# A change to a kernel

A Trainium2 kernel in Tile. Each change is traced through the code before it is run; then its result is given, and at the end why.

## The inputs

The reference program's inputs, by name, type and shape:

~~~text
x: float32 [1, 4096, 512]
ctx_1024: float32 [1, 3202, 512]
itok_BxS2_4_31999: int32 [1, 3202]
ctxb_2048x64: float32 [1, 3202, 64]
L0_xattn_A: float32 [64, 64]
L0_xattn_Bmat: float32 [512, 64]
L0_xattn_Cmat: float32 [64, 512]
L0_xattn_W_in: float32 [512, 512]
L0_xattn_b_in: float32 [512]
L0_xattn_W_qkv: float32 [1536, 512]
L0_xattn_b_qkv: float32 [1536]
L0_xattn_W_o: float32 [512, 512]
L0_xattn_b_o: float32 [512]
L0_xattn_W_prog: float32 [512, 64]
L0_xattn_b_prog: float32 [512]
L0_xattn_g1: float32 [512]
L0_xattn_beta1: float32 [512]
L0_xattn_g2: float32 [512]
L0_xattn_beta2: float32 [512]
~~~

## The kernel

This version passes the check below.

~~~python
from contextlib import ExitStack
import concourse.bass as bass
import concourse.tile as tile
from concourse import mybir
from concourse.masks import make_identity
from concourse._compat import with_exitstack
F32 = mybir.dt.float32
BF16 = mybir.dt.bfloat16
I32 = mybir.dt.int32
AF = mybir.ActivationFunctionType
ALU = mybir.AluOpType
AX = mybir.AxisListType
PSUM = bass.MemoryType.PSUM
DRAM = bass.MemoryType.DRAM
T, S2, H, NH, HD, NS = 4096, 3202, 512, 8, 64, 64
P = 128
NC = H // P
CK = 124
NCH = -(-S2 // CK)
GC = 4
QB = 512
NQB = T // QB
NT = QB // P
MK = 458
NMK = -(-S2 // MK)
EPS = 1e-5
L = 16
WARM = 8
NCK = T // L // 2
TOL = 2.0**-21
def keys(c):
    return min(CK, S2 - c * CK)
@with_exitstack
def xattn_ssm_kernel(
    ctx: ExitStack,
    tc: tile.TileContext,
    x: bass.AP,
    ctx_in: bass.AP,
    ctxb: bass.AP,
    at: bass.AP,
    bmat: bass.AP,
    cmat: bass.AP,
    w_in: bass.AP,
    b_in: bass.AP,
    wqkv_t: bass.AP,
    b_qkv: bass.AP,
    wo_t: bass.AP,
    b_o: bass.AP,
    wprog_t: bass.AP,
    b_prog: bass.AP,
    g1: bass.AP,
    beta1: bass.AP,
    g2: bass.AP,
    beta2: bass.AP,
    out: bass.AP,
):
    nc = tc.nc
    dram = ctx.enter_context(tc.tile_pool(name="dram", bufs=1, space=DRAM))
    x1d = dram.tile([T, H], F32, name="x1d")
    const = ctx.enter_context(tc.tile_pool(name="const", bufs=1))
    u = const.tile([P, L, NCK], F32, name="u")
    ident = const.tile([P, P], F32, name="ident")
    make_identity(nc, ident)
    ident_b = const.tile([P, P], BF16, name="ident_b")
    nc.vector.tensor_copy(ident_b, ident)
    ones = const.tile([P, HD], F32, name="ones")
    nc.vector.memset(ones, 1.0)
    neg_half = const.tile([P, 1], F32, name="neg_half")
    nc.gpsimd.memset(neg_half, -0.5)
    negone = const.tile([P, P], BF16, name="negone")
    nc.vector.memset(negone, 0.0)
    nc.vector.memset(negone[0:3], -1.0)
    nc.vector.memset(negone[HD : HD + 3], -1.0)
    g1s = const.tile([P, NC], F32, name="g1s")
    be1s = const.tile([P, NC], F32, name="be1s")
    g2s = const.tile([P, NC], F32, name="g2s")
    be2s = const.tile([P, NC], F32, name="be2s")
    bqkv = const.tile([P, 3 * NC], F32, name="bqkv")
    for t, src in ((g1s, g1), (be1s, beta1), (g2s, g2), (be2s, beta2), (bqkv, b_qkv)):
        nc.sync.dma_start(t, src)
    wc = const.tile([P, NC, NS], F32, name="wc")
    bu = const.tile([P, 1], F32, name="bu")
    rowb = const.tile([P, H], F32, name="rowb")
    modb = const.tile([P, H], F32, name="modb")
    a_t = const.tile([P, P], F32, name="a_t")
    nc.vector.memset(a_t, 0.0)
    actx = ctx.enter_context(ExitStack())
    kv = actx.enter_context(tc.tile_pool(name="kv", bufs=1))
    kt = kv.tile([P, NC, S2], F32, name="kt")
    v = kv.tile([CK, NCH, H], F32, name="v")
    wq = kv.tile([P, NC, H], F32, name="wq")
    wo = kv.tile([P, NC, H], F32, name="wo")
    ln = actx.enter_context(tc.tile_pool(name="ln", bufs=2))
    def normalize(xt, n, name):
        st = ln.tile([P, nc.vector.BN_STATS_DIM], F32, tag="st", name=f"st_{name}")
        nc.vector.bn_stats(st[:n], xt[:n])
        mv = ln.tile([P, nc.vector.BN_AGGR_DIM], F32, tag="mv", name=f"mv_{name}")
        nc.vector.bn_aggr(mv[:n], st[:n])
        ve = ln.tile([P, 1], F32, tag="ve", name=f"ve_{name}")
        nc.gpsimd.tensor_scalar(ve[:n], mv[:n, 1:2], EPS, None, ALU.add)
        rstd = ln.tile([P, 1], F32, tag="rstd", name=f"rstd_{name}")
        nc.gpsimd.tensor_tensor(rstd[:n], ve[:n], neg_half[:n], ALU.pow)
        xh = ln.tile([P, H], F32, tag="xh", name=f"xh_{name}")
        nc.vector.tensor_scalar(
            xh[:n], xt[:n], mv[:n, 0:1], rstd[:n], ALU.subtract, ALU.mult
        )
        return xh
    def transposed(pool, tag, dst, xh, n, name, copy):
        tp = pool.tile([P, NC, P], F32, tag=tag, name=f"tp_{name}")
        for c in range(NC):
            nc.tensor.transpose(
                tp[:, c, :n], xh[:n, c * P : (c + 1) * P], ident[:n, :n]
            )
        copy(dst, tp[:, :, :n])
    prep = ExitStack()
    kps = prep.enter_context(tc.tile_pool(name="kps", bufs=2, space=PSUM))
    wp = prep.enter_context(tc.tile_pool(name="wkv", bufs=1))
    cin = prep.enter_context(tc.tile_pool(name="cin", bufs=3))
    ctp = prep.enter_context(tc.tile_pool(name="cT", bufs=2))
    wk = wp.tile([P, NC, H], F32, name="wk")
    wv = wp.tile([P, NC, H], F32, name="wv")
    wsrc = wqkv_t.rearrange("(c p) o -> p c o", p=P)
    nc.scalar.dma_start(wk, wsrc[:, :, H : 2 * H])
    nc.scalar.dma_start(wv, wsrc[:, :, 2 * H : 3 * H])
    nc.scalar.dma_start(wq, wsrc[:, :, 0:H])
    nc.scalar.dma_start(wo, wo_t.rearrange("(c p) o -> p c o", p=P))
    bias = const.tile([P, 3 * NC], F32, name="bias")
    for k, w in ((1, wk), (2, wv), (0, wq)):
        pb = kps.tile([P, 512], F32, tag="t", name=f"pb_{k}")
        for o in range(NC):
            for i in range(NC):
                nc.tensor.matmul(
                    pb[:, o : o + 1],
                    w[:, i, o * P : (o + 1) * P],
                    be1s[:, i : i + 1],
                    start=(i == 0),
                    stop=(i == NC - 1),
                )
        nc.vector.tensor_tensor(
            bias[:, k * NC : (k + 1) * NC],
            pb[:, :NC],
            bqkv[:, k * NC : (k + 1) * NC],
            ALU.add,
        )
        for i in range(NC):
            nc.vector.tensor_scalar(
                w[:, i, :], w[:, i, :], g1s[:, i : i + 1], None, ALU.mult
            )
    nc.vector.tensor_scalar(bias[:, :NC], bias[:, :NC], HD**-0.5, None, ALU.mult)
    for g in range(0, NCH, GC):
        chunks = range(g, min(g + GC, NCH))
        k0 = g * CK
        n_g = sum(keys(c) for c in chunks)
        ct = ctp.tile([P, NC, GC * CK], F32, tag="ct", name=f"ct_{g}")
        for c in chunks:
            n, o = keys(c), (c - g) * CK
            xt = cin.tile([CK, H], F32, tag="cx", name=f"cx_{c}")
            nc.sync.dma_start(xt[:n], ctx_in[c * CK : c * CK + n, :])
            xh = normalize(xt, n, f"c{c}")
            copy = nc.vector.tensor_copy if c % 2 else nc.scalar.copy
            transposed(kps, "t", ct[:, :, o : o + n], xh, n, f"c{c}", copy)
            pv = kps.tile([P, 512], F32, tag="v", name=f"pv_{c}")
            for i in range(NC):
                nc.tensor.matmul(
                    pv[:n, :H],
                    ct[:, i, o : o + n],
                    wv[:, i, :],
                    start=(i == 0),
                    stop=(i == NC - 1),
                )
            nc.scalar.copy(v[:n, c, :], pv[:n, :H])
        for hp in range(NC):
            pk = kps.tile([P, 512], F32, tag="k", name=f"pk_{g}_{hp}", bufs=3)
            for i in range(NC):
                nc.tensor.matmul(
                    pk[:, :n_g],
                    wk[:, i, hp * P : (hp + 1) * P],
                    ct[:, i, :n_g],
                    start=(i == 0),
                    stop=(i == NC - 1),
                )
            nc.scalar.activation(
                kt[:, hp, k0 : k0 + n_g],
                pk[:, :n_g],
                AF.Identity,
                bias=bias[:, NC + hp : NC + hp + 1],
            )
    prep.close()
    ps_s = actx.enter_context(tc.tile_pool(name="ps_s", bufs=2, space=PSUM))
    ps_x = actx.enter_context(tc.tile_pool(name="ps_x", bufs=1, space=PSUM))
    ps_o = actx.enter_context(tc.tile_pool(name="ps_o", bufs=1, space=PSUM))
    ps_m = actx.enter_context(tc.tile_pool(name="ps_m", bufs=1, space=PSUM))
    with tc.tile_pool(name="prep", bufs=1) as pp:
        for k in (0, NS):
            nc.scalar.dma_start(a_t[k : k + NS, k : k + NS], at)
        win = pp.tile([P, NC, H], F32, name="win")
        nc.scalar.dma_start(win, w_in.rearrange("(c p) i -> p c i", p=P))
        bm = pp.tile([P, NC, NS], F32, name="bm")
        nc.scalar.dma_start(bm, bmat.rearrange("(c p) s -> p c s", p=P))
        bi = pp.tile([P, NC], F32, name="bi")
        nc.scalar.dma_start(bi, b_in)
        pb = ps_o.tile([P, 512], F32, tag="o", name="pb")
        for c in range(NC):
            nc.tensor.matmul(
                pb[:NS, 0:1], bm[:, c, :], bi[:, c : c + 1], start=(c == 0), stop=False
            )
        for i in range(NC):
            pw = ps_m.tile([P, 512], F32, tag="m", name=f"pw_{i}")
            for c in range(NC):
                nc.tensor.matmul(
                    pw[:, :NS],
                    win[:, c, i * P : (i + 1) * P],
                    bm[:, c, :],
                    start=(c == 0),
                    stop=(c == NC - 1),
                )
            nc.vector.tensor_copy(wc[:, i, :], pw[:, :NS])
        for i in range(NC):
            nc.tensor.matmul(
                pb[:NS, 0:1], wc[:, i, :], be2s[:, i : i + 1], start=False, stop=(i == NC - 1)
            )
        for k in (0, NS):
            nc.vector.tensor_copy(bu[k : k + NS], pb[:NS, 0:1])
        for i in range(NC):
            nc.vector.tensor_scalar(
                wc[:, i, :], wc[:, i, :], g2s[:, i : i + 1], None, ALU.mult
            )
        nf = S2 // CK
        cb = pp.tile([CK, NCH, NS], F32, name="cb")
        nc.scalar.dma_start(
            cb[:, :nf, :], ctxb[: nf * CK, :].rearrange("(c p) d -> p c d", p=CK)
        )
        nc.scalar.dma_start(cb[: keys(nf), nf, :], ctxb[nf * CK :, :])
        wp_t = pp.tile([NS, H], F32, name="wp_t")
        nc.scalar.dma_start(wp_t, wprog_t)
        bp = pp.tile([1, 2, H], F32, name="bp")
        nc.scalar.dma_start(bp[:, 0, :], b_prog)
        nc.scalar.dma_start(bp[:, 1, :], b_o.rearrange("(a h) -> a h", a=1))
        pm = ps_m.tile([P, 512], F32, tag="m", name="pm")
        for c in range(NCH):
            n = keys(c)
            nc.tensor.matmul(
                pm[:NS, 0:1],
                cb[:n, c, :],
                ones[:n, 0:1],
                start=(c == 0),
                stop=(c == NCH - 1),
            )
        mean = pp.tile([NS, 1], F32, name="mean")
        nc.vector.tensor_scalar(mean, pm[:NS, 0:1], 1.0 / S2, None, ALU.mult)
        ones_row = pp.tile([1, P], F32, name="ones_row")
        nc.vector.memset(ones_row, 1.0)
        def rows(dst, k, name, terms):
            pr = ps_m.tile([P, 512], F32, tag="m", name=f"pr_{name}")
            for i, (left, right) in enumerate(terms):
                nc.tensor.matmul(
                    pr[0:1, :], left, right, start=(i == 0), stop=(i == len(terms) - 1)
                )
            row = pp.tile([1, H], F32, name=f"row_{name}")
            nc.vector.tensor_tensor(row, pr[0:1, :], bp[:, k, :], ALU.add)
            pmod = ps_m.tile([P, 512], F32, tag="m", name=f"pmod_{name}")
            nc.tensor.matmul(pmod, ones_row, row, start=True, stop=True)
            nc.vector.tensor_copy(dst, pmod)
        rows(modb, 0, "mod", [(mean, wp_t)])
        rows(
            rowb,
            1,
            "o",
            [
                (bias[:, 2 * NC + c : 2 * NC + c + 1], wo[:, c, :])
                for c in range(NC)
            ],
        )
    xp = actx.enter_context(tc.tile_pool(name="xp", bufs=2))
    xnp = actx.enter_context(tc.tile_pool(name="xnp", bufs=2))
    qp = actx.enter_context(tc.tile_pool(name="qp", bufs=6))
    pp_ = actx.enter_context(tc.tile_pool(name="pp", bufs=3))
    accp = actx.enter_context(tc.tile_pool(name="accp", bufs=2))
    op = actx.enter_context(tc.tile_pool(name="op", bufs=5))
    small = actx.enter_context(tc.tile_pool(name="small", bufs=2))
    parts = [kv.tile([P, NT, P], BF16, name=f"parts{i}") for i in range(2)]
    for t in parts:
        nc.vector.memset(t, 0.0)
    qt, shift, o_t = {}, {}, {}
    def queries(Q):
        xns = []
        for half in range(2):
            xn = xnp.tile([P, NC, QB // 2], F32, tag="xn", name=f"xn_{Q}_{half}")
            xns.append(xn)
            for t in range(NT // 2):
                r = Q * QB + half * QB // 2 + t * P
                xt = xp.tile([P, H], F32, tag="x", name=f"x_{r}", bufs=3)
                nc.sync.dma_start(xt, x[r : r + P, :])
                xh = normalize(xt, P, f"x{r}")
                yield
                transposed(
                    ps_m, "m", xn[:, :, t * P : (t + 1) * P], xh, P, f"x{r}",
                    nc.vector.tensor_copy,
                )
                yield
        for hp in range(NC):
            pq = ps_m.tile([P, 512], F32, tag="m", name=f"pq_{Q}_{hp}")
            for half in range(2):
                for i in range(NC):
                    nc.tensor.matmul(
                        pq[:, half * 256 : half * 256 + 256],
                        wq[:, i, hp * P : (hp + 1) * P],
                        xns[half][:, i, :],
                        start=(i == 0),
                        stop=(i == NC - 1),
                    )
            t = qp.tile([P, QB], F32, tag="q", name=f"q_{Q}_{hp}")
            nc.scalar.activation(
                t, pq, AF.Identity, bias=bias[:, hp : hp + 1], scale=HD**-0.5
            )
            qt[Q, hp] = t
            yield
    def maxima(Q, hp):
        q = qt[Q, hp]
        m = small.tile([P, NT, 2], F32, tag="m", name=f"m_{Q}_{hp}")
        for t in range(NT):
            mx = small.tile([P, 2, NMK], F32, tag="mx", name=f"mx_{Q}_{hp}_{t}")
            for j in range(NMK):
                k0 = j * MK
                n = min(MK, S2 - k0)
                s = ps_x.tile([P, 2, 512], F32, tag="x", name=f"s1_{Q}_{hp}_{t}_{j}")
                for a in range(2):
                    r = slice(a * HD, (a + 1) * HD)
                    nc.tensor.matmul(
                        s[:, a, :n],
                        q[r, t * P : (t + 1) * P],
                        kt[r, hp, k0 : k0 + n],
                        start=True,
                        stop=True,
                    )
                nc.vector.tensor_reduce(mx[:, :, j], s[:, :, :n], AX.X, ALU.max)
                if j < NMK - 1:
                    yield
            nc.vector.tensor_reduce(m[:, t, :], mx, AX.X, ALU.max)
            yield
        part = parts[(Q * NC + hp) % 2]
        for k in range(3):
            to = part.rearrange("p t (a k) -> p t a k", a=2)[:, :, :, k]
            nc.vector.tensor_copy(to, m)
            if k < 2:
                nc.vector.tensor_tensor(m, m, to, ALU.subtract)
        yield
        tp = ps_m.tile([P, QB], BF16, tag="m", name=f"tm_{Q}_{hp}")
        for t in range(NT):
            nc.tensor.transpose(tp[:, t * P : (t + 1) * P], part[:, t, :], ident_b)
        sh = small.tile([P, QB], BF16, tag="sh", name=f"sh_{Q}_{hp}")
        nc.vector.tensor_copy(sh, tp)
        shift[Q, hp] = sh
        yield
    def finish(Q, hp, po, acc):
        o = op.tile([P, QB], F32, tag="o", name=f"o_{Q}_{hp}")
        nc.scalar.copy(o, po)
        yield
        yield
        pd = ps_m.tile([P, QB], F32, tag="m", name=f"pd_{Q}_{hp}")
        for a in range(2):
            nc.tensor.matmul(
                pd[a * HD : (a + 1) * HD, :], ones[:CK], acc[:CK, a, :], start=True, stop=True
            )
        rd = op.tile([P, QB], F32, tag="rd", name=f"rd_{Q}_{hp}", bufs=1)
        for t in range(NT):
            nc.vector.reciprocal(
                rd[:, t * P : (t + 1) * P], pd[:, t * P : (t + 1) * P]
            )
            yield
        nc.vector.tensor_tensor(o, o, rd, ALU.mult)
        o_t[Q, hp] = o
        yield
    def project(Q):
        for t in range(NT):
            r = Q * QB + t * P
            xt = xp.tile([P, H], F32, tag="x", name=f"xr_{r}", bufs=3)
            nc.sync.dma_start(xt, x[r : r + P, :])
            nc.gpsimd.tensor_tensor(xt, xt, rowb, ALU.add)
            yield
            pa = ps_m.tile([P, H], F32, tag="m", name=f"pa_{r}")
            for c in range(NC):
                nc.tensor.matmul(
                    pa,
                    o_t[Q, c][:, t * P : (t + 1) * P],
                    wo[:, c, :],
                    start=(c == 0),
                    stop=(c == NC - 1),
                )
            x1 = xp.tile([P, H], F32, tag="x1", name=f"x1_{r}")
            nc.vector.tensor_tensor(x1, pa, xt, ALU.add)
            yield
            nc.gpsimd.tensor_tensor(xt, x1, modb, ALU.add)
            nc.sync.dma_start(x1d[r : r + P, :], xt)
            xh = normalize(x1, P, f"y{r}")
            yield
            xn = xp.tile([P, NC, P], F32, tag="xn2", name=f"xn2_{r}", bufs=1)
            transposed(ps_m, "m", xn, xh, P, f"y{r}", nc.vector.tensor_copy)
            yield
            half, c0 = divmod(r // L, NCK)
            hs = slice(half * NS, (half + 1) * NS)
            pu = ps_m.tile([P, P], F32, tag="m", name=f"pu_{r}")
            for c in range(NC):
                nc.tensor.matmul(
                    pu[hs], wc[:, c, :], xn[:, c, :], start=(c == 0), stop=(c == NC - 1)
                )
            nc.vector.tensor_scalar(
                u[hs, :, c0 : c0 + P // L].rearrange("s j c -> s c j"),
                pu[hs].rearrange("s (c j) -> s c j", j=L),
                bu[hs],
                None,
                ALU.add,
            )
            yield
    units = [(Q, hp) for Q in range(NQB) for hp in range(NC)]
    first, rest = [], []
    def step():
        for g in (first, rest):
            if g:
                if next(g[0], "end") == "end":
                    g.pop(0)
                return
    def drain(g):
        for _ in g:
            pass
    def product(w, c):
        hp, po, p = w["hp"], w["po"], w["p"].pop(c)
        n = keys(c)
        for a in range(2):
            nc.tensor.matmul(
                po[a * HD : (a + 1) * HD, :],
                v[:n, c, hp * P + a * HD : hp * P + (a + 1) * HD],
                p[:n, a, :],
                start=(c == 0),
                stop=(c == NCH - 1),
            )
    drain(queries(0))
    drain(maxima(0, 0))
    prev = None
    for i, (Q, hp) in enumerate(units):
        if hp == 0 and Q > 0:
            rest.append(project(Q - 1))
        if hp == 1 and Q + 1 < NQB:
            rest.append(queries(Q + 1))
        q, sh = qt[Q, hp], shift[Q, hp]
        nxt = maxima(*units[i + 1]) if i + 1 < len(units) else iter(())
        pieces, done = NT * NMK + 2, 0
        w = dict(hp=hp, p={})
        acc = accp.tile([P, 2, QB], F32, tag="acc", name=f"acc_{Q}_{hp}")
        for c in range(NCH):
            n = keys(c)
            s = ps_s.tile([P, 2, QB], F32, tag="s", name=f"s2_{Q}_{hp}_{c}")
            for a in range(2):
                r = slice(a * HD, (a + 1) * HD)
                nc.tensor.matmul(
                    s[:n, a, :],
                    kt[r, hp, c * CK : c * CK + n],
                    q[r],
                    start=True,
                    stop=False,
                )
            due = -(-pieces * (c + 1) // NCH)
            next(nxt, None)
            done += 1
            for a in range(2):
                r = slice(a * HD, (a + 1) * HD)
                nc.tensor.matmul(s[:n, a, :], negone[r, :n], sh[r], start=False, stop=True)
            p = pp_.tile([P, 2, QB], F32, tag="p", name=f"p_{Q}_{hp}_{c}")
            nc.scalar.activation(p[:n], s[:n], AF.Exp)
            if c == 0:
                nc.gpsimd.tensor_copy(acc[:n], p[:n])
            else:
                nc.gpsimd.tensor_tensor(acc[:n], acc[:n], p[:n], ALU.add)
            w["p"][c] = p
            if c == 0:
                if prev is not None:
                    product(prev, NCH - 1)
                    first.append(finish(*units[i - 1], prev["po"], prev["acc"]))
                w["po"] = None
            else:
                if c == 1:
                    w["po"] = ps_o.tile([P, QB], F32, tag="o", name=f"po_{Q}_{hp}")
                product(w, c - 1)
            if done < due:
                next(nxt, None)
                done += 1
            step()
        drain(nxt)
        w["acc"] = acc
        prev = w
    product(prev, NCH - 1)
    first.append(finish(*units[-1], prev["po"], prev["acc"]))
    rest.append(project(NQB - 1))
    while first or rest:
        step()
    actx.close()
    sp = ctx.enter_context(tc.tile_pool(name="sp", bufs=1))
    c2 = sp.tile([P, H], F32, name="c2")
    for k in (0, NS):
        nc.sync.dma_start(c2[k : k + NS], cmat)
    a_half = sp.tile([P, P], F32, name="a_half")
    nc.vector.tensor_scalar(a_half, a_t, 0.5, None, ALU.mult)
    c_half = sp.tile([P, H], F32, name="c_half")
    nc.vector.tensor_scalar(c_half, c2, 0.5, None, ALU.mult)
    thp = ctx.enter_context(tc.tile_pool(name="thp", bufs=2))
    yp = ctx.enter_context(tc.tile_pool(name="yp", bufs=3))
    ps_z = ctx.enter_context(tc.tile_pool(name="ps_z", bufs=5, space=PSUM))
    ps_y = ctx.enter_context(tc.tile_pool(name="ps_y", bufs=3, space=PSUM))
    us = sp.tile([P, NCK], F32, name="us")
    nc.vector.memset(us[:, 0:1], 0.0)
    nc.vector.tensor_copy(us[:, 1:], u[:, L - 1, : NCK - 1])
    nc.vector.tensor_copy(us[NS:, 0:1], u[:NS, L - 1, NCK - 1 :])
    he = [sp.tile([P, NCK], F32, name=f"he{i}") for i in range(2)]
    h = sp.tile([P, L, NCK], F32, name="h")
    ok = sp.tile([P, NCK], F32, name="ok")
    def move(dst, t):
        nc.vector.tensor_copy(dst[:, 1:], t[:, : NCK - 1])
        nc.vector.tensor_copy(dst[NS:, 0:1], t[:NS, NCK - 1 :])
    def sweep(first, start, name, each=None):
        banks = {}
        for j in range(first, L):
            q = j // 4
            if q not in banks:
                z = ps_z.tile([P, 4, NCK], F32, tag="z", name=f"z_{name}_{q}")
                if q:
                    nc.tensor.matmul(
                        z, a_t, u[:, 4 * q - 1 : 4 * q + 3, :], start=True, stop=True
                    )
                else:
                    nc.tensor.matmul(z[:, 0, :], a_t, us, start=True, stop=True)
                    nc.tensor.matmul(
                        z[:, 1:, :], a_t, u[:, :3, :], start=False, stop=True,
                        skip_group_check=True,
                    )
                banks[q] = z
            zj = banks[q][:, j % 4, :]
            before = h[:, j - 1, :] if j > first else start
            if before is not None:
                nc.tensor.matmul(
                    zj, a_half, before, start=False, stop=True, skip_group_check=True
                )
            th = thp.tile([P, NCK], F32, tag="th", name=f"th_{name}_{j}")
            nc.scalar.activation(th, zj, AF.Tanh, scale=0.5)
            nc.vector.scalar_tensor_tensor(h[:, j, :], th, 1.0, zj, ALU.add, ALU.mult)
            if each is not None:
                each(j)
    x1r = x1d.rearrange("(v c j) o -> v j c o", v=2, j=L)
    outr = out.rearrange("(v c j) o -> v j c o", v=2, j=L)
    def output(j, name):
        for v in range(2):
            s = slice(v * NS, (v + 1) * NS)
            xr = yp.tile([P, H], F32, tag=f"xr{v}", name=f"xr_{name}_{j}_{v}")
            nc.sync.dma_start(xr, x1r[v, j])
            py = ps_y.tile([P, H], F32, tag="y", name=f"py_{name}_{j}_{v}")
            nc.tensor.matmul(py, h[s, j, :], c_half[s], start=True, stop=False)
            nc.tensor.matmul(py, u[s, j, :], c2[s], start=False, stop=True)
            y = yp.tile([P, H], F32, tag=f"y{v}", name=f"y_{name}_{j}_{v}")
            nc.vector.tensor_tensor(y, py, xr, ALU.add)
            nc.scalar.dma_start(outr[v, j], y)
    for t in he:
        nc.vector.memset(t[:, 0:1], 0.0)
    sweep(L - WARM, None, "a")
    move(he[0], h[:, L - 1, :])
    sweep(0, he[0], "b")
    move(he[1], h[:, L - 1, :])
    sweep(0, he[1], "c", each=lambda j: output(j, "c"))
    top = sp.tile([P, 1], F32, name="top")
    nc.vector.tensor_reduce(
        top, h[:, L - 1, :], AX.X, ALU.max, apply_absolute_value=True
    )
    nc.vector.tensor_scalar(top, top, TOL, None, ALU.mult)
    df = sp.tile([P, NCK], F32, name="df")
    move(he[0], h[:, L - 1, :])
    nc.vector.tensor_tensor(df, he[0], he[1], ALU.subtract)
    nc.vector.tensor_scalar(ok, df, top, None, ALU.is_le)
    nc.vector.tensor_scalar(df, df, -1.0, None, ALU.mult)
    nc.vector.tensor_scalar(df, df, top, None, ALU.is_le)
    nc.vector.tensor_tensor(ok, ok, df, ALU.mult)
    bad = sp.tile([P, 1], F32, name="bad")
    nc.vector.tensor_reduce(bad, ok, AX.X, ALU.add, negate=True)
    nc.vector.tensor_scalar(bad, bad, float(NCK), None, ALU.add)
    pbad = ps_y.tile([P, H], F32, tag="y", name="pbad")
    nc.tensor.matmul(pbad[0:1, 0:1], bad, ones[:, 0:1], start=True, stop=True)
    nbad = sp.tile([1, 1], I32, name="nbad")
    nc.vector.tensor_copy(nbad, pbad[0:1, 0:1])
    n = nc.values_load(nbad[0:1, 0:1], min_val=0, max_val=P * NCK)
    with tc.If(n > 0):
        with tc.For_i(0, 2 * NCK, 1):
            sweep(0, he[0], "r")
            move(he[0], h[:, L - 1, :])
        for j in range(L):
            output(j, "r")
def _columns(a):
    return a.reshape(-1, P).T
_L = "L0_xattn_"
_INS = [
    ("x", lambda a: a[0]),
    ("ctx_1024", lambda a: a[0]),
    ("ctxb_2048x64", lambda a: a[0]),
    (_L + "A", lambda a: a.T),
    (_L + "Bmat", None),
    (_L + "Cmat", None),
    (_L + "W_in", None),
    (_L + "b_in", _columns),
    (_L + "W_qkv", lambda a: a.T),
    (_L + "b_qkv", _columns),
    (_L + "W_o", lambda a: a.T),
    (_L + "b_o", None),
    (_L + "W_prog", lambda a: a.T),
    (_L + "b_prog", lambda a: a.reshape(1, -1)),
    (_L + "g1", _columns),
    (_L + "beta1", _columns),
    (_L + "g2", _columns),
    (_L + "beta2", _columns),
]
def kernel(**inputs):
    import numpy as _np
    import concourse.bacc as _bacc
    import concourse.tile as _tile
    from concourse import mybir as _mybir
    from concourse.bass_utils import run_bass_kernel_spmd as _run
    nc = _bacc.Bacc("TRN2", target_bir_lowering=False, num_devices=1)
    arrays, args = {}, []
    for name, lay in _INS:
        a = _np.asarray(inputs[name])
        a = _np.ascontiguousarray(lay(a) if lay else a)
        arrays[f"in_{name}_dram"] = a
        args.append(
            nc.dram_tensor(
                f"in_{name}_dram", a.shape, _mybir.dt.from_np(a.dtype), kind="ExternalInput"
            ).ap()
        )
    args.append(nc.dram_tensor("out_dram", (T, H), F32, kind="ExternalOutput").ap())
    with _tile.TileContext(nc) as tc:
        xattn_ssm_kernel(tc, *args)
    r = _run(nc, [arrays], core_ids=[0])
    return r.results[0]["out_dram"].reshape(1, T, H)
~~~

## The check

Each version is built for the chip and then run in the instruction-level simulator with its race detector on. The run must end, and the outputs must be finite and agree with the reference within bounds. A version can fail by a data race, a semaphore race, a deadlock, NaN or inf, wrong values, a read of memory that it has not written, or a refusal by the build. The simulator fills memory that was never written with NaN and refuses most reads of bytes that still belong to an earlier tile. Tile gives a tile its slot at its first write; tiles of one tag take their slots in the order in which the code first writes them, while other ready work may be reordered; a deadlock over slots is found when the kernel is built. The race detector takes semaphore waits and drains, with what follows from them, as order. Queue order serves between TensorE's matmuls and transposes, except in the row-tile case below; on another engine it does not order a compute instruction's write after an earlier compute instruction's read, whatever the distance. It also counts as data races, when nothing orders them, two engines on one PSUM bank and 32-partition quadrant, reads included; two matmuls from different row tiles of one tiling mode into one bank and quadrant; and two Pool instructions in which different Q7 cores both read or both write the same 16 partitions, the cores being counted from each operand's start partition. A wait on an engine's compute instruction covers its earlier compute instructions. Most reads of SBUF or PSUM bytes last written under another tensor's name are refused, padding included.

## Change 1, to the kernel above

~~~diff
--- before.py
+++ after.py
@@ -15,21 +15,24 @@
 T, S2, H, NH, HD, NS = 4096, 3202, 512, 8, 64, 64
 P = 128
 NC = H // P
+NCH = 26
 CK = 124
-NCH = -(-S2 // CK)
+NDC = NCH // 2
 GC = 4
 QB = 512
 NQB = T // QB
 NT = QB // P
-MK = 458
-NMK = -(-S2 // MK)
+QU = QB // 2
+LAG = 2
 EPS = 1e-5
 L = 16
 WARM = 8
 NCK = T // L // 2
 TOL = 2.0**-21
 def keys(c):
-    return min(CK, S2 - c * CK)
+    return CK if c < GC else CK - 1
+def key0(c):
+    return c * (CK - 1) + min(c, GC)
 @with_exitstack
 def xattn_ssm_kernel(
     ctx: ExitStack,
@@ -57,20 +60,18 @@
     nc = tc.nc
     dram = ctx.enter_context(tc.tile_pool(name="dram", bufs=1, space=DRAM))
     x1d = dram.tile([T, H], F32, name="x1d")
+    kd = dram.tile([NC, NDC, P, 2 * CK], F32, name="kd")
+    vd = dram.tile([NC, NDC, CK, 2, P], F32, name="vd")
     const = ctx.enter_context(tc.tile_pool(name="const", bufs=1))
     u = const.tile([P, L, NCK], F32, name="u")
     ident = const.tile([P, P], F32, name="ident")
     make_identity(nc, ident)
-    ident_b = const.tile([P, P], BF16, name="ident_b")
-    nc.vector.tensor_copy(ident_b, ident)
     ones = const.tile([P, HD], F32, name="ones")
     nc.vector.memset(ones, 1.0)
     neg_half = const.tile([P, 1], F32, name="neg_half")
     nc.gpsimd.memset(neg_half, -0.5)
-    negone = const.tile([P, P], BF16, name="negone")
-    nc.vector.memset(negone, 0.0)
-    nc.vector.memset(negone[0:3], -1.0)
-    nc.vector.memset(negone[HD : HD + 3], -1.0)
+    sel = const.tile([4, 4, P], F32, name="sel")
+    nc.vector.tensor_copy(sel, ident[:4, :4].unsqueeze(2).to_broadcast([4, 4, P]))
     g1s = const.tile([P, NC], F32, name="g1s")
     be1s = const.tile([P, NC], F32, name="be1s")
     g2s = const.tile([P, NC], F32, name="g2s")
@@ -86,8 +87,6 @@
     nc.vector.memset(a_t, 0.0)
     actx = ctx.enter_context(ExitStack())
     kv = actx.enter_context(tc.tile_pool(name="kv", bufs=1))
-    kt = kv.tile([P, NC, S2], F32, name="kt")
-    v = kv.tile([CK, NCH, H], F32, name="v")
     wq = kv.tile([P, NC, H], F32, name="wq")
     wo = kv.tile([P, NC, H], F32, name="wo")
     ln = actx.enter_context(tc.tile_pool(name="ln", bufs=2))
@@ -96,9 +95,9 @@
         nc.vector.bn_stats(st[:n], xt[:n])
         mv = ln.tile([P, nc.vector.BN_AGGR_DIM], F32, tag="mv", name=f"mv_{name}")
         nc.vector.bn_aggr(mv[:n], st[:n])
+        rstd = ln.tile([P, 1], F32, tag="rstd", name=f"rstd_{name}")
         ve = ln.tile([P, 1], F32, tag="ve", name=f"ve_{name}")
         nc.gpsimd.tensor_scalar(ve[:n], mv[:n, 1:2], EPS, None, ALU.add)
-        rstd = ln.tile([P, 1], F32, tag="rstd", name=f"rstd_{name}")
         nc.gpsimd.tensor_tensor(rstd[:n], ve[:n], neg_half[:n], ALU.pow)
         xh = ln.tile([P, H], F32, tag="xh", name=f"xh_{name}")
         nc.vector.tensor_scalar(
@@ -149,13 +148,13 @@
     nc.vector.tensor_scalar(bias[:, :NC], bias[:, :NC], HD**-0.5, None, ALU.mult)
     for g in range(0, NCH, GC):
         chunks = range(g, min(g + GC, NCH))
-        k0 = g * CK
+        k0 = key0(g)
         n_g = sum(keys(c) for c in chunks)
         ct = ctp.tile([P, NC, GC * CK], F32, tag="ct", name=f"ct_{g}")
         for c in chunks:
-            n, o = keys(c), (c - g) * CK
+            n, o = keys(c), key0(c) - k0
             xt = cin.tile([CK, H], F32, tag="cx", name=f"cx_{c}")
-            nc.sync.dma_start(xt[:n], ctx_in[c * CK : c * CK + n, :])
+            nc.sync.dma_start(xt[:n], ctx_in[key0(c) : key0(c) + n, :])
             xh = normalize(xt, n, f"c{c}")
             copy = nc.vector.tensor_copy if c % 2 else nc.scalar.copy
             transposed(kps, "t", ct[:, :, o : o + n], xh, n, f"c{c}", copy)
@@ -168,7 +167,11 @@
                     start=(i == 0),
                     stop=(i == NC - 1),
                 )
-            nc.scalar.copy(v[:n, c, :], pv[:n, :H])
+            vs = cin.tile([CK, NC, P], F32, tag="vs", name=f"vs_{c}")
+            nc.scalar.copy(vs[:n], pv[:n, :H])
+            nc.sync.dma_start(
+                vd[:, c // 2, :n, c % 2, :].rearrange("h p d -> p h d"), vs[:n]
+            )
         for hp in range(NC):
             pk = kps.tile([P, 512], F32, tag="k", name=f"pk_{g}_{hp}", bufs=3)
             for i in range(NC):
@@ -179,17 +182,18 @@
                     start=(i == 0),
                     stop=(i == NC - 1),
                 )
+            ks = cin.tile([P, GC * CK], F32, tag="ks", name=f"ks_{g}_{hp}")
             nc.scalar.activation(
-                kt[:, hp, k0 : k0 + n_g],
-                pk[:, :n_g],
-                AF.Identity,
-                bias=bias[:, NC + hp : NC + hp + 1],
-            )
+                ks[:, :n_g], pk[:, :n_g], AF.Identity, bias=bias[:, NC + hp : NC + hp + 1]
+            )
+            for c in chunks[::2]:
+                n, o = 2 * keys(c), key0(c) - k0
+                nc.sync.dma_start(kd[hp, c // 2, :, :n], ks[:, o : o + n])
     prep.close()
     ps_s = actx.enter_context(tc.tile_pool(name="ps_s", bufs=2, space=PSUM))
-    ps_x = actx.enter_context(tc.tile_pool(name="ps_x", bufs=1, space=PSUM))
+    ps_b = actx.enter_context(tc.tile_pool(name="ps_b", bufs=1, space=PSUM))
     ps_o = actx.enter_context(tc.tile_pool(name="ps_o", bufs=1, space=PSUM))
-    ps_m = actx.enter_context(tc.tile_pool(name="ps_m", bufs=1, space=PSUM))
+    ps_m = actx.enter_context(tc.tile_pool(name="ps_m", bufs=2, space=PSUM))
     with tc.tile_pool(name="prep", bufs=1) as pp:
         for k in (0, NS):
             nc.scalar.dma_start(a_t[k : k + NS, k : k + NS], at)
@@ -225,12 +229,14 @@
             nc.vector.tensor_scalar(
                 wc[:, i, :], wc[:, i, :], g2s[:, i : i + 1], None, ALU.mult
             )
-        nf = S2 // CK
         cb = pp.tile([CK, NCH, NS], F32, name="cb")
+        a = GC * CK
         nc.scalar.dma_start(
-            cb[:, :nf, :], ctxb[: nf * CK, :].rearrange("(c p) d -> p c d", p=CK)
+            cb[:, :GC, :], ctxb[:a, :].rearrange("(c p) d -> p c d", p=CK)
         )
-        nc.scalar.dma_start(cb[: keys(nf), nf, :], ctxb[nf * CK :, :])
+        nc.scalar.dma_start(
+            cb[: CK - 1, GC:, :], ctxb[a:, :].rearrange("(c p) d -> p c d", p=CK - 1)
+        )
         wp_t = pp.tile([NS, H], F32, name="wp_t")
         nc.scalar.dma_start(wp_t, wprog_t)
         bp = pp.tile([1, 2, H], F32, name="bp")
@@ -271,31 +277,28 @@
                 for c in range(NC)
             ],
         )
+    kp = actx.enter_context(tc.tile_pool(name="kp", bufs=NDC + 3))
+    sp_ = actx.enter_context(tc.tile_pool(name="sp_", bufs=NDC + LAG + 3))
     xp = actx.enter_context(tc.tile_pool(name="xp", bufs=2))
     xnp = actx.enter_context(tc.tile_pool(name="xnp", bufs=2))
     qp = actx.enter_context(tc.tile_pool(name="qp", bufs=6))
-    pp_ = actx.enter_context(tc.tile_pool(name="pp", bufs=3))
     accp = actx.enter_context(tc.tile_pool(name="accp", bufs=2))
-    op = actx.enter_context(tc.tile_pool(name="op", bufs=5))
+    op = actx.enter_context(tc.tile_pool(name="op", bufs=6))
     small = actx.enter_context(tc.tile_pool(name="small", bufs=2))
-    parts = [kv.tile([P, NT, P], BF16, name=f"parts{i}") for i in range(2)]
-    for t in parts:
-        nc.vector.memset(t, 0.0)
-    qt, shift, o_t = {}, {}, {}
+    qt, o_t = {}, {}
     def queries(Q):
         xns = []
         for half in range(2):
-            xn = xnp.tile([P, NC, QB // 2], F32, tag="xn", name=f"xn_{Q}_{half}")
+            xn = xnp.tile([P, NC, QU], F32, tag="xn", name=f"xn_{Q}_{half}")
             xns.append(xn)
             for t in range(NT // 2):
-                r = Q * QB + half * QB // 2 + t * P
+                r = Q * QB + half * QU + t * P
                 xt = xp.tile([P, H], F32, tag="x", name=f"x_{r}", bufs=3)
                 nc.sync.dma_start(xt, x[r : r + P, :])
                 xh = normalize(xt, P, f"x{r}")
                 yield
                 transposed(
-                    ps_m, "m", xn[:, :, t * P : (t + 1) * P], xh, P, f"x{r}",
-                    nc.vector.tensor_copy,
+                    ps_m, "m", xn[:, :, t * P : (t + 1) * P], xh, P, f"x{r}", nc.scalar.copy
                 )
                 yield
         for hp in range(NC):
@@ -303,7 +306,7 @@
             for half in range(2):
                 for i in range(NC):
                     nc.tensor.matmul(
-                        pq[:, half * 256 : half * 256 + 256],
+                        pq[:, half * QU : (half + 1) * QU],
                         wq[:, i, hp * P : (hp + 1) * P],
                         xns[half][:, i, :],
                         start=(i == 0),
@@ -315,61 +318,113 @@
             )
             qt[Q, hp] = t
             yield
-    def maxima(Q, hp):
-        q = qt[Q, hp]
-        m = small.tile([P, NT, 2], F32, tag="m", name=f"m_{Q}_{hp}")
-        for t in range(NT):
-            mx = small.tile([P, 2, NMK], F32, tag="mx", name=f"mx_{Q}_{hp}_{t}")
-            for j in range(NMK):
-                k0 = j * MK
-                n = min(MK, S2 - k0)
-                s = ps_x.tile([P, 2, 512], F32, tag="x", name=f"s1_{Q}_{hp}_{t}_{j}")
-                for a in range(2):
-                    r = slice(a * HD, (a + 1) * HD)
-                    nc.tensor.matmul(
-                        s[:, a, :n],
-                        q[r, t * P : (t + 1) * P],
-                        kt[r, hp, k0 : k0 + n],
-                        start=True,
-                        stop=True,
+    def scores(w, c):
+        n, q = keys(2 * c), w["q"]
+        s = ps_s.tile([P, 2, 2, QU], F32, tag="s", name=f"s_{w['name']}_{c}")
+        for b in range(2):
+            for a in range(2):
+                r = slice(a * HD, (a + 1) * HD)
+                nc.tensor.matmul(
+                    s[:n, a, b, :],
+                    w["k"][c][r, b * n : (b + 1) * n],
+                    q[r],
+                    start=True,
+                    stop=True,
+                )
+        t = sp_.tile([CK, 2, 2, QU], F32, tag="s", name=f"p_{w['name']}_{c}")
+        w["s"][c] = t
+        nc.scalar.copy(t[:n], s[:n])
+        if c == 0:
+            w["top"] = accp.tile([CK, 2, 2, QU], F32, tag="top", name=f"top_{w['name']}")
+            nc.vector.tensor_copy(w["top"][:n], s[:n])
+        else:
+            nc.vector.tensor_tensor(w["top"][:n], s[:n], w["top"][:n], ALU.max)
+    def maximum(w):
+        m = small.tile([P, 2, 2], F32, tag="m", name=f"m_{w['name']}")
+        for t in range(2):
+            tp = ps_m.tile([P, 2, 2, CK], F32, tag="m", name=f"tt_{w['name']}_{t}")
+            for a in range(2):
+                for b in range(2):
+                    nc.tensor.transpose(
+                        tp[:, a, b, :],
+                        w["top"][:, a, b, t * P : (t + 1) * P],
+                        ident[:CK, :CK],
                     )
-                nc.vector.tensor_reduce(mx[:, :, j], s[:, :, :n], AX.X, ALU.max)
-                if j < NMK - 1:
-                    yield
-            nc.vector.tensor_reduce(m[:, t, :], mx, AX.X, ALU.max)
-            yield
-        part = parts[(Q * NC + hp) % 2]
-        for k in range(3):
-            to = part.rearrange("p t (a k) -> p t a k", a=2)[:, :, :, k]
-            nc.vector.tensor_copy(to, m)
-            if k < 2:
-                nc.vector.tensor_tensor(m, m, to, ALU.subtract)
+            nc.vector.tensor_reduce(
+                m[:, t, :], tp.rearrange("p a b k -> p a (b k)"), AX.X, ALU.max
+            )
         yield
-        tp = ps_m.tile([P, QB], BF16, tag="m", name=f"tm_{Q}_{hp}")
-        for t in range(NT):
-            nc.tensor.transpose(tp[:, t * P : (t + 1) * P], part[:, t, :], ident_b)
-        sh = small.tile([P, QB], BF16, tag="sh", name=f"sh_{Q}_{hp}")
-        nc.vector.tensor_copy(sh, tp)
-        shift[Q, hp] = sh
-        yield
-    def finish(Q, hp, po, acc):
-        o = op.tile([P, QB], F32, tag="o", name=f"o_{Q}_{hp}")
-        nc.scalar.copy(o, po)
+        tm = ps_m.tile([P, 512], F32, tag="m", name=f"tm_{w['name']}")
+        nc.tensor.transpose(tm[:4, :P], m.rearrange("p t a -> p (t a)"), ident)
+        mt = small.tile([4, P], F32, tag="mt", name=f"mt_{w['name']}")
+        nc.scalar.copy(mt, tm[:4, :P])
+        mb = ps_b.tile([P, 2, QU], F32, tag="b", name=f"mb_{w['name']}")
+        w["mb"] = mb
+        for t in range(2):
+            for a in range(2):
+                nc.tensor.matmul(
+                    mb[:CK, a, t * P : (t + 1) * P],
+                    sel[:, 2 * t + a, :CK],
+                    mt,
+                    start=True,
+                    stop=True,
+                )
+    def weights(w, c):
+        n, t = keys(2 * c), w["s"][c]
+        nc.vector.tensor_tensor(
+            t[:n],
+            t[:n],
+            w["mb"][:n].unsqueeze(2).to_broadcast([n, 2, 2, QU]),
+            ALU.subtract,
+        )
+        w["exp"] = lambda: nc.scalar.activation(t[:n], t[:n], AF.Exp)
+        def sums():
+            if c == 0:
+                w["acc"] = accp.tile(
+                    [CK, 2, 2, QU], F32, tag="acc", name=f"acc_{w['name']}"
+                )
+                nc.gpsimd.tensor_copy(w["acc"][:n], t[:n])
+            else:
+                nc.gpsimd.tensor_tensor(w["acc"][:n], w["acc"][:n], t[:n], ALU.add)
+        w["sums"] = sums
+    def product(w, c):
+        n, t = keys(2 * c), w["s"].pop(c)
+        if c == 0:
+            w["po"] = ps_o.tile([P, 2, QU], F32, tag="o", name=f"po_{w['name']}")
+        for b in range(2):
+            for a in range(2):
+                nc.tensor.matmul(
+                    w["po"][a * HD : (a + 1) * HD, 0, :],
+                    vts[(*w["at"][:2], c)][:n, b, a * HD : (a + 1) * HD],
+                    t[:n, a, b, :],
+                    start=(c == 0 and b == 0),
+                    stop=(c == NDC - 1 and b == 1),
+                )
+    def finish(w):
+        Q, hp, half = w["at"]
+        if half == 0:
+            o_t[Q, hp] = op.tile([P, QB], F32, tag="o", name=f"o_{Q}_{hp}")
+        o = o_t[Q, hp][:, half * QU : (half + 1) * QU]
+        nc.scalar.copy(o, w["po"][:, 0, :])
         yield
         yield
-        pd = ps_m.tile([P, QB], F32, tag="m", name=f"pd_{Q}_{hp}")
-        for a in range(2):
-            nc.tensor.matmul(
-                pd[a * HD : (a + 1) * HD, :], ones[:CK], acc[:CK, a, :], start=True, stop=True
-            )
-        rd = op.tile([P, QB], F32, tag="rd", name=f"rd_{Q}_{hp}", bufs=1)
-        for t in range(NT):
+        pd = ps_m.tile([P, 512], F32, tag="m", name=f"pd_{w['name']}")
+        for b in range(2):
+            for a in range(2):
+                nc.tensor.matmul(
+                    pd[a * HD : (a + 1) * HD, :QU],
+                    ones[:CK],
+                    w["acc"][:, a, b, :],
+                    start=(b == 0),
+                    stop=(b == 1),
+                )
+        rd = op.tile([P, QU], F32, tag="rd", name=f"rd_{w['name']}", bufs=2)
+        for t in range(2):
             nc.vector.reciprocal(
                 rd[:, t * P : (t + 1) * P], pd[:, t * P : (t + 1) * P]
             )
             yield
-        nc.vector.tensor_tensor(o, o, rd, ALU.mult)
-        o_t[Q, hp] = o
+        nc.gpsimd.tensor_tensor(o, o, rd, ALU.mult)
         yield
     def project(Q):
         for t in range(NT):
@@ -395,7 +450,7 @@
             xh = normalize(x1, P, f"y{r}")
             yield
             xn = xp.tile([P, NC, P], F32, tag="xn2", name=f"xn2_{r}", bufs=1)
-            transposed(ps_m, "m", xn, xh, P, f"y{r}", nc.vector.tensor_copy)
+            transposed(ps_m, "m", xn, xh, P, f"y{r}", nc.scalar.copy)
             yield
             half, c0 = divmod(r // L, NCK)
             hs = slice(half * NS, (half + 1) * NS)
@@ -412,85 +467,71 @@
                 ALU.add,
             )
             yield
-    units = [(Q, hp) for Q in range(NQB) for hp in range(NC)]
-    first, rest = [], []
+    units = [(Q, hp, half) for Q in range(NQB) for hp in range(NC) for half in range(2)]
+    steps = [(i, c) for i in range(len(units)) for c in range(NDC)]
+    ws, first, rest = {}, [], []
     def step():
         for g in (first, rest):
             if g:
                 if next(g[0], "end") == "end":
                     g.pop(0)
                 return
-    def drain(g):
-        for _ in g:
-            pass
-    def product(w, c):
-        hp, po, p = w["hp"], w["po"], w["p"].pop(c)
-        n = keys(c)
-        for a in range(2):
-            nc.tensor.matmul(
-                po[a * HD : (a + 1) * HD, :],
-                v[:n, c, hp * P + a * HD : hp * P + (a + 1) * HD],
-                p[:n, a, :],
-                start=(c == 0),
-                stop=(c == NCH - 1),
-            )
-    drain(queries(0))
-    drain(maxima(0, 0))
-    prev = None
-    for i, (Q, hp) in enumerate(units):
-        if hp == 0 and Q > 0:
-            rest.append(project(Q - 1))
-        if hp == 1 and Q + 1 < NQB:
-            rest.append(queries(Q + 1))
-        q, sh = qt[Q, hp], shift[Q, hp]
-        nxt = maxima(*units[i + 1]) if i + 1 < len(units) else iter(())
-        pieces, done = NT * NMK + 2, 0
-        w = dict(hp=hp, p={})
-        acc = accp.tile([P, 2, QB], F32, tag="acc", name=f"acc_{Q}_{hp}")
-        for c in range(NCH):
-            n = keys(c)
-            s = ps_s.tile([P, 2, QB], F32, tag="s", name=f"s2_{Q}_{hp}_{c}")
-            for a in range(2):
-                r = slice(a * HD, (a + 1) * HD)
-                nc.tensor.matmul(
-                    s[:n, a, :],
-                    kt[r, hp, c * CK : c * CK + n],
-                    q[r],
-                    start=True,
-                    stop=False,
-                )
-            due = -(-pieces * (c + 1) // NCH)
-            next(nxt, None)
-            done += 1
-            for a in range(2):
-                r = slice(a * HD, (a + 1) * HD)
-                nc.tensor.matmul(s[:n, a, :], negone[r, :n], sh[r], start=False, stop=True)
-            p = pp_.tile([P, 2, QB], F32, tag="p", name=f"p_{Q}_{hp}_{c}")
-            nc.scalar.activation(p[:n], s[:n], AF.Exp)
+    for _ in queries(0):
+        pass
+    kts, vts = {}, {}
+    def load_k(i, c):
+        Q, hp, half = units[i]
+        if half == 0:
+            t = kp.tile([P, 2 * CK], F32, tag="k", name=f"k_{Q}_{hp}_{c}")
+            nc.sync.dma_start(t, kd[hp, c])
+            kts[Q, hp, c] = t
+    def load_v(i, c):
+        Q, hp, half = units[i]
+        if half == 0:
+            t = kp.tile([CK, 2, P], F32, tag="v", name=f"v_{Q}_{hp}_{c}")
+            nc.sync.dma_start(t, vd[hp, c])
+            vts[Q, hp, c] = t
+    AHEAD = 2
+    for g in range(AHEAD):
+        load_k(*steps[g])
+    for g in range(len(steps) + NDC + LAG + 1):
+        if g + AHEAD < len(steps):
+            load_k(*steps[g + AHEAD])
+        if g < len(steps):
+            i, c = steps[g]
+            Q, hp, half = units[i]
             if c == 0:
-                nc.gpsimd.tensor_copy(acc[:n], p[:n])
-            else:
-                nc.gpsimd.tensor_tensor(acc[:n], acc[:n], p[:n], ALU.add)
-            w["p"][c] = p
-            if c == 0:
-                if prev is not None:
-                    product(prev, NCH - 1)
-                    first.append(finish(*units[i - 1], prev["po"], prev["acc"]))
-                w["po"] = None
-            else:
-                if c == 1:
-                    w["po"] = ps_o.tile([P, QB], F32, tag="o", name=f"po_{Q}_{hp}")
-                product(w, c - 1)
-            if done < due:
-                next(nxt, None)
-                done += 1
-            step()
-        drain(nxt)
-        w["acc"] = acc
-        prev = w
-    product(prev, NCH - 1)
-    first.append(finish(*units[-1], prev["po"], prev["acc"]))
-    rest.append(project(NQB - 1))
+                ws[i] = dict(
+                    name=f"{Q}_{hp}_{half}", at=units[i], s={}, k={},
+                    q=qt[Q, hp][:, half * QU : (half + 1) * QU],
+                )
+                if (hp, half) == (1, 0) and Q + 1 < NQB:
+                    rest.append(queries(Q + 1))
+            ws[i]["k"][c] = kts[Q, hp, c]
+        b = g - NDC - LAG
+        if 0 <= b + AHEAD < len(steps):
+            load_v(*steps[b + AHEAD])
+        if 0 <= b < len(steps):
+            weights(ws[steps[b][0]], steps[b][1])
+        if g < len(steps):
+            scores(ws[i], c)
+        if 0 <= b < len(steps):
+            ws[steps[b][0]]["exp"]()
+            ws[steps[b][0]]["sums"]()
+        if 0 <= b - 1 < len(steps):
+            j, d = steps[b - 1]
+            product(ws[j], d)
+            if d == NDC - 1:
+                first.append(finish(ws[j]))
+                if units[j][1:] == (NC - 1, 1):
+                    rest.insert(0, project(units[j][0]))
+        for back, start in ((1, True), (2, False)):
+            if 0 <= g - back < len(steps) and steps[g - back][1] == NDC - 1:
+                j = steps[g - back][0]
+                if start:
+                    ws[j]["max"] = maximum(ws[j])
+                next(ws[j]["max"], None)
+        step()
     while first or rest:
         step()
     actx.close()
~~~

### Trace

1. Hunks in order.
- Constants: `NCH = 26`, `NDC = 13`, `QU = 256`, `LAG = 2`; new `keys` and `key0`.
- DRAM tiles `kd` [4, 13, 128, 248] and `vd` [4, 13, 124, 2, 128]; `sel` [4, 4, 128] replaces `ident_b` and `negone`.
- Resident `kt` and `v` are removed.
- `rstd` is declared earlier; its first write does not move.
- Prep loop: offsets come from `key0`; V goes through `vs` to `vd`, K through `ks` to `kd`.
- PSUM pools: `ps_s` 2, `ps_b` 1, `ps_o` 1, `ps_m` 2.
- `cb` is loaded in two DMAs, of 124 and 123 rows per chunk.
- New pools `kp` (bufs 16) and `sp_` (bufs 18); `op` 6; `parts` removed.
- `queries` and `project` copy transposes on ScalarE.
- New `scores`, `maximum`, `weights`, `product`, `finish`.
- New main loop with `load_k` and `load_v`.

2. Chunk arithmetic. 4 × 124 + 22 × 123 = 496 + 2706 = 3202 = S2. `key0(4)` = 492 + 4 = 496; `key0(25)` = 3075 + 4 = 3079, and 3079 + 123 = 3202. Do the two chunks of a pair have equal length? Pairs (0,1) and (2,3) have 124, the pairs from (4,5) on have 123, so `keys(2 * c)` serves both. The second `cb` DMA splits 2706 rows as 22 × 123, and `pm` reads `cb[:n, c, :]` only. The indices agree.

3. Prep space. In PSUM the tags t, v, k take 2 + 2 + 3 = 7 banks. In SBUF `vs` adds 3 × 2048 B and `ks` 3 × 1984 B, while `kt` (51232 B) and `v` (53248 B) leave. `nc.scalar.copy(vs[:n], pv[:n, :H])` pairs [n, 4, 128] with [n, 512]: 512 contiguous elements per partition on both sides. Whether the builder wants equal ranks is not visible in the printed lines; a small risk stays.

4. Attention PSUM. `s` [P, 2, 2, 256] fp32 is 4 KiB, 2 banks × 2 = 4; `mb` 2 KiB, 1; `po` 1; tag "m" 2. The largest "m" tile is 2 KiB, `tp` being 4 × 124 × 4 = 1984 B. Total 8 of 8.

5. Attention SBUF per partition, in bytes.
- const: `u` 8192, `sel` 2048, `rowb` and `modb` 4096, `wc` 1024, `ident` and `a_t` 1024, small tiles about 600: about 17000.
- `wq`, `wo` 16384; `ln` about 4400.
- `kp`: 16 × 992 + 16 × 1024 = 32256. `sp_`: 18 × 4096 = 73728.
- `xp`: 6144 + 4096 + 2048 = 12288; `xnp` 8192; `qp` 12288.
- `accp`: two tags × 2 × 4096 = 16384; `op`: 12288 + 2048 = 14336; `small` about 1100.

The sum is about 208350 B against about 212992 B usable (208 KiB, by the Trainium skill, "SBUF — State Buffer"). The margin is about 4.5 KiB; slot padding costs far less, so it fits narrowly.

6. Who writes `kd` before `nc.sync.dma_start(t, kd[hp, c])`? The only writer is `nc.sync.dma_start(kd[hp, c // 2, :, :n], ks[:, o : o + n])` with `n = 2 * keys(c)`.
- g = 0: chunks 0 and 2, n = 248, so pairs 0 and 1 are written in full.
- g = 4: chunk 4, n = 246, o = 0; chunk 6, n = 246, o = 738 − 492 = 246 in group terms (`key0(6)` − `key0(4)` = 742 − 496 = 246). Pairs 2 and 3 get columns 0..245.
- g = 24: chunk 24, n = 246, pair 12.

Columns 246 and 247 of pairs 2..12 have no writer. `load_k` reads `kd[hp, c]` whole, 248 columns, with no `:n`. At loop trip g = 0, `load_k(*steps[2])` loads pair 2 for hp 0 and reads those two unwritten columns on all 128 partitions.

7. The same question for `vd`. The writer covers `vd[:, c // 2, :n, c % 2, :]`, so for pairs 2..12 rows 0..122 only. `load_v` reads `vd[hp, c]`, all 124 rows. It starts when b + 2 = 0, at g = 13; pair 2 is loaded at g = 15 and reads unwritten row 123.

8. Are those bytes consumed? `scores` reads `w["k"][c][r, b * n : (b + 1) * n]`, at most column 245 for n = 123. `product` reads `vts[...][:n, b, ...]`, rows 0..122. The NaN fill would stay outside every matmul, so no NaN reaches an output this way. What remains is the DMA read itself of DRAM that the kernel never wrote, on every schedule.

9. `scores`. Heads a = 0, 1 are different row tiles; `s[:n, a, b, :]` puts a at a stride of 2 KiB, so each row tile has its own bank. The two b groups share a bank, but each is one matmul with `start=True`; by the Trainium skill, "PSUM — Partial Sum Buffer", that flag clears bits and leaves data. ScalarE and VectorE both read `s`, one tile, and Tile serializes same-bank pairs of two engines within a tensor. `top` row 123 is written at c = 0 (n = 124), so the full transposes in `maximum` read written bytes; `acc` likewise before `pd`.

10. `maximum`. `m` flattens as (t a), so `tm` row 2t + a matches `sel[:, 2 * t + a, :CK]`, a one-hot row that broadcasts it exactly. All four matmuls start at partition 0 and fill disjoint columns of `mb`. The subtract in `weights` has one PSUM input, and the Pool instructions touch SBUF only, starting at partition 0.

11. Order in the loop. Unit i ends `scores` at g = 13i + 12; `maximum` runs at 13i + 13 and writes `mb` at 13i + 14; `weights` starts at 13i + 15. The last `weights` of unit i − 1 is at 13i + 14, earlier in that trip than the `mb` write, so one slot suffices. An `s` tile lives from g to g + 16: 17 of 18 slots. `po` of the next unit is first written at 13i + 29, after the `finish` copy at 13i + 28. `acc` of unit i + 2 comes at 13i + 41, after `pd` at 13i + 30. K tiles of a head pair live until the second half: load at 26k + c − 2, last read at 26k + 13 + c, within 16 slots. V follows the same pattern.

12. Accumulation. `po` takes `start` at c = 0, b = 0 for each a; the two halves are in different quadrants, so the groups are independent. `pd` is arranged the same way. `project` is inserted in `rest` while `first` has priority, so the last `finish` is traced before `o_t` is read. `queries(Q + 1)` needs 13 steps among 78 trips, of which `finish` takes about 36 and `project` at most 21: enough.

13. Weighing. Space, slots, banks and values close. The certain fault is the whole-tile load in `load_k` of pair 2 at g = 0, which reads columns 246..247 of `kd` that no instruction wrote; the `vd` row 123 read follows at g = 15. A build refusal (tight SBUF, rank mismatch in the `vs` copy) would come earlier but is only possible. If the simulator let a DMA carry the NaN fill unremarked, the kernel would pass, or the fill could be flagged as NaN. The forecast is a failure by a read of unwritten memory.

Verdict before the run: it reads memory that it has not written, or goes out of bounds (chance of passing: 27 in 100).

### Result

The version produced NaN or inf.

~~~text
NonfiniteError: kd_58 has 256 nan elements, 0.8064516129032258%
~~~

## Trying a fix

Steps 6 and 7 already found this fault. The 256 NaN elements in `kd_58` are columns 246 and 247 on 128 partitions, and 256 of 128 × 248 = 31744 is the reported 0.806%. Row 123 of `vd` is the same slip in `load_v`.

~~~diff
--- before.py
+++ after.py
@@ -484,5 +484,6 @@
         if half == 0:
             t = kp.tile([P, 2 * CK], F32, tag="k", name=f"k_{Q}_{hp}_{c}")
-            nc.sync.dma_start(t, kd[hp, c])
+            n = 2 * keys(2 * c)
+            nc.sync.dma_start(t[:, :n], kd[hp, c, :, :n])
             kts[Q, hp, c] = t
     def load_v(i, c):
@@ -490,5 +491,6 @@
         if half == 0:
             t = kp.tile([CK, 2, P], F32, tag="v", name=f"v_{Q}_{hp}_{c}")
-            nc.sync.dma_start(t, vd[hp, c])
+            n = keys(2 * c)
+            nc.sync.dma_start(t[:n], vd[hp, c, :n])
             vts[Q, hp, c] = t
     AHEAD = 2
~~~

Each load now covers just what prep wrote: 248 or 246 columns of `kd`, 124 or 123 rows of `vd`. `scores` and `product` stop at the same bounds, so the unloaded tails of the SBUF tiles stay unread. No tile, slot or bank changes, and the build already accepted the rest. What remains is a race or wrong values later in the run, which the early NaN hid; steps 9 to 12 give no sign of one. Chance of passing: 87 in 100.

The patched version passed the check.

The run confirms that both loads, cut to the slices that prep wrote, pass the check; the patched version was not run on a chip. The patch cures the fault: the unwritten bytes are no longer read, and the staging through `kd` and `vd` stays whole. It adds no wait and gives up nothing of the change. The failing run stopped on `kd`, so no run tested the `load_v` hunk alone, and its need rests on the code.

## Why change 1 failed

The deciding rule comes from the message: NaN in the slice of a DRAM tile being read stops the run, whether or not a later instruction uses it. Before the change K and V stayed in `kt` and `v`, no DMA reloaded them from DRAM, and each read took just columns or rows that an earlier instruction had written.

By the code only the checker objects: `scores` and `product` stop inside the written part, so stale bytes would reach no result on a chip (not run).

The trace in hindsight. Steps 6 and 7 decided it and hold. The result settles the doubt in step 13: the simulator did not let the DMA carry the fill unremarked, and it reported the unwritten read as NaN elements, a form that step 13 named only as an alternative. The build went through, so the SBUF total of step 5 fits and the `vs` copy is accepted; step 3 had left that copy to unprinted builder behaviour. The pass of the patched version agrees with steps 9 to 12, which found no further fault.

To carry over. When a change stages chunks of unequal length in a DRAM tile sized for the longest, compare the slice of each reloading DMA with the slice its writer covered. A whole-tile reload reads the NaN fill, and the simulator stops on it even if no compute instruction uses those bytes.
